# A change to a kernel

A Trainium2 kernel in raw Bass. Each change is traced through the code before it is run; then its result is given, and at the end why.

## The inputs

From the reference program:

~~~python
kernel_name = 'mk_gnn_preln_d4_gnn_r8_034a32'
~~~

The reference program's inputs, by name, type and shape:

~~~text
x: float32 [6250, 128]
src: int32 [100000]
dst: int32 [100000]
edge_attr_64: float32 [100000, 64]
edge_weight: float32 [100000]
edge_weight1: float32 [100000, 1]
L0_gnn_Wf1: float32 [1, 64]
L0_gnn_bf1: float32 [64]
L0_gnn_Wf2: float32 [64, 64]
L0_gnn_bf2: float32 [64]
L0_gnn_Wi1: float32 [128, 128]
L0_gnn_bi1: float32 [128]
L0_gnn_Wi2: float32 [128, 128]
L0_gnn_bi2: float32 [128]
L0_gnn_gamma: float32 [128]
L0_gnn_beta: float32 [128]
L0_gnn_mov_mean: float32 [128]
L0_gnn_mov_var: float32 [128]
L1_gnn_W: float32 [2, 128, 128]
L1_gnn_att_src: float32 [2, 128]
L1_gnn_att_dst: float32 [2, 128]
L1_gnn_bias: float32 [2, 128]
L1_gnn_gamma: float32 [2, 128]
L1_gnn_beta: float32 [2, 128]
L2_gnn_global_state: float32 [64]
L2_gnn_Wm1: float32 [128, 256]
L2_gnn_bm1: float32 [128]
L2_gnn_Wm2: float32 [128, 128]
L2_gnn_bm2: float32 [128]
L2_gnn_Wu1: float32 [128, 320]
L2_gnn_bu1: float32 [128]
L2_gnn_Wu2: float32 [128, 128]
L2_gnn_bu2: float32 [128]
L2_gnn_ln_g: float32 [128]
L2_gnn_ln_b: float32 [128]
L3_gnn_W: float32 [128, 128]
L3_gnn_att_src: float32 [8, 16]
L3_gnn_att_dst: float32 [8, 16]
L3_gnn_bias: float32 [128]
~~~

## The kernel

This version passes the check below. Parts that the changes do not touch are left out, as marked.

~~~python
from contextlib import ExitStack, contextmanager
import concourse.bass as bass
from concourse import mybir
F32 = mybir.dt.float32
I32 = mybir.dt.int32
BF16 = mybir.dt.bfloat16
ALU = mybir.AluOpType
ACT = mybir.ActivationFunctionType
AX = mybir.AxisListType
P = 128
N = 6250
E = 100000
# ... lines 13 to 19 left out
NBP = GN * NG
FULL = N // P
REST = N - FULL * P
EP, EC = 125, 800
G = 8
MAX_TILES = (E + NODE_TILES * (P - 1)) // P
NT = -(-MAX_TILES // (2 * G)) * 2 * G
ITERS = NT // (2 * G)
SLOTS = NT * P
NTP = NT + G
DEEP = 4
# ... lines 31 to 35 left out
RW = 72
R_DLOC, R_SRC, R_POS, R_W, R_SLOC = 64, 65, 66, 67, 68
# ... lines 38 to 45 left out
class Steps:
    def __init__(self, eng, sem, start=0):
        self.eng, self.sem, self.start, self.n = eng, sem, start, 0
    def then(self, ins):
        ins.then_inc(self.sem, 1)
        self.n += 1
        self.eng.wait_ge(self.sem, self.start + self.n)
def later(i):
    return not (isinstance(i, int) and i == 0)
def looped(eng, n, body):
    body(0, True)
    with eng.Fori(1, n) as i:
        body(i, False)
def gnn(nc, a, out):
    ctx = ExitStack()
    names = [0]
    def sem(name):
        names[0] += 1
        return nc.alloc_semaphore(name=f"{name}_{names[0]}")
    @contextmanager
    def stage_of_work():
        before = nc.snapshot_sems()
# ... lines 68 to 77 left out
    oh_d = dram("onehots", [NT // G, P, G * P])
    turned_d = dram("onehots_turned", [NT // G, P, G * P], BF16)
    tab_d = [dram(f"node_table{i}", [NBP * P, w]) for i, w in enumerate((D + 1, D + 1, D, D + 8))]
    with ctx:
# ... lines 82 to 84 left out
        iota_row = sb("iota_row", [P, P])
# ... lines 86 to 88 left out
        src_ix = sb("src_ix", [P, NT + DEEP * G], I32)
# ... lines 90 to 95 left out
        XI = sb("XI", [P, NBP, D])
# ... lines 97 to 151 left out
        def setup():
            arenas = [[t[:, :, :].rearrange("p b f -> p (b f)"), 0] for t in (Y, XI, H)]
# ... lines 154 to 206 left out
            with stage_of_work():
                attr_in, meta_in, scattered = ([sem(f"{n}{h}") for h in range(2)] for n in ("attr_in", "meta_in", "scattered"))
                tick, cleared, root_asked, root_done, chunk_ready, chunk_steps, x_in, msgs_padded = (
                    sem(n) for n in ("tick", "cleared", "root_asked", "root_done", "chunk_ready", "chunk_steps", "x_in",
                                     "msgs_padded"))
                attr_v = a["edge_attr_64"].rearrange("(p c) w -> p c w", c=EC)
                nodes_in = sem("nodes_in")
                consts, pads, edges_in, weights_in, filled, steps_v, steps_p = (
                    sem("consts"), sem("pads"), sem("edges_in"), sem("weights_in"), sem("filled"),
                    sem("steps_v"), sem("steps_p"))
                loop_a, loop_b, loop_c, counts_ready, offs_in_psum = (
                    sem(n) for n in ("loop_a", "loop_b", "loop_c", "counts_ready", "offs_in_psum"))
                filt_ready, cos_ready, upto_ready, upto_turned, reached_ready, tiles_counted = (
                    sem(n) for n in ("filt_ready", "cos_ready", "upto_ready", "upto_turned", "reached_ready", "tiles_counted"))
                tanh_ready, tanh_used = ([sem(f"{n}{h}") for h in range(2)] for n in ("tanh_ready", "tanh_used"))
                masked_s, slots_s, heads_in, att_ready, filter_taken = (
                    sem(n) for n in ("masked_s", "slots_s", "heads_in", "att_ready", "filter_taken"))
                wT_ready, wT_copied, cvec_ready, steps_a = sem("wT_ready"), sem("wT_copied"), sem("cvec_ready"), sem("steps_a")
                x_zero, bnv, bns = sem("x_zero"), sem("bnv"), sem("bns")
                NW = len(vec) + len(mat) + 7 + 9
                with nc.Block() as block:
                    @block.sync
                    def _(sp):
# ... lines 230 to 232 left out
                        sp.dma_start(wf1, a["L0_gnn_Wf1"].to_broadcast([P, NF])).then_inc(edges_in, 16)
                        sp.dma_start(bf1, a["L0_gnn_bf1"].unsqueeze(0).to_broadcast([P, NF])).then_inc(edges_in, 16)
                        sp.dma_start(bf2, a["L0_gnn_bf2"].unsqueeze(0).to_broadcast([P, NF])).then_inc(edges_in, 16)
                        sp.dma_start(wf2, a["L0_gnn_Wf2"].unsqueeze(0).to_broadcast([P, NF, NF])).then_inc(edges_in, 16)
                        for t, v in vec.values():
                            sp.dma_start(t[:, :], v.unsqueeze(0).to_broadcast([P, D])).then_inc(weights_in, 16)
# ... lines 239 to 253 left out
                        sp.dma_start(rec_d.rearrange("(k p j) w -> p k (j w)", p=P, j=G),
                                     pad_rec[:, :].unsqueeze(1).to_broadcast([P, NT // G, G * RW])).then_inc(filled, 16)
                        msg_v = msg_d.rearrange("(k p j) w -> p k (j w)", p=P, j=G)
                        scatter_rounds = EC // (2 * SC)
                        part = NT // G // scatter_rounds
                        left = NT // G - part * scatter_rounds
                        def pad_messages(k, n):
                            sp.dma_start(msg_v[:, bass.ds(k, n), :],
                                         pad_msg.unsqueeze(1).to_broadcast([P, n, G * MW])).then_inc(msgs_padded, 16)
                        def body(i, first):
                            if not first:
                                pad_messages(i * part, part)
                            for h in range(2):
                                if not first:
                                    sp.wait_ge(scattered[h], i * (16 * SC))
                                sp.dma_start(rec[h][:, :, 0:EA],
                                             attr_v[:, bass.ds((2 * i + h) * SC, SC), :]).then_inc(attr_in[h], 16)
                        looped(sp, scatter_rounds, body)
# ... lines 272 to 276 left out
                    def _(pool):
                        st = Steps(pool, steps_p)
                        st.then(pool.memset(ident[:, :], 0.0))
                        st.then(pool.affine_select(out=ident[:, :], in_=ident[:, :], compare_op=ALU.not_equal, fill=1.0,
                                                   base=0, pattern=[[-1, P]], channel_multiplier=1))
                        st.then(pool.tensor_copy(ident_b[:, :], ident[:, :]))
                        st.then(pool.memset(tri[:, :], 1.0))
                        st.then(pool.affine_select(out=tri[:, :], in_=tri[:, :], compare_op=ALU.is_gt, fill=0.0,
                                                   base=0, pattern=[[1, P]], channel_multiplier=-1))
                        st.then(pool.memset(ones[:, :], 1.0))
                        st.then(pool.memset(src_ix[:, NT:NT + DEEP * G], 0))
                        st.then(pool.iota(iota_row[:, :], [[1, P]], base=0, channel_multiplier=0,
                                          allow_small_or_imprecise_dtypes=True))
                        st.then(pool.iota(iota_t[:, :], [[1, NTP]], base=0, channel_multiplier=0,
                                          allow_small_or_imprecise_dtypes=True))
                        st.then(pool.memset(zero1[:, :], 0.0))
                        pool.sem_inc(consts, 1)
                        pr = pad_rec[:, :].rearrange("p (j w) -> p j w", w=RW)
                        pm = pad_msg[:, :].rearrange("p (j w) -> p j w", w=MW)
                        st.then(pool.memset(pad_rec[:, :], 0.0))
                        st.then(pool.memset(pad_msg[:, :], 0.0))
# ... lines 298 to 303 stand in the diff
                        pool.sem_inc(x_zero, 1)
                        c = D // 8
                        st.then(pool.memset(head_of[:, :], 1.0))
                        st.then(pool.affine_select(out=head_of[:, :], in_=head_of[:, :], compare_op=ALU.is_ge, fill=0.0,
                                                   base=0, pattern=[[-c, 8]], channel_multiplier=1))
                        st.then(pool.affine_select(out=head_of[:, :], in_=head_of[:, :], compare_op=ALU.is_ge, fill=0.0,
                                                   base=c - 1, pattern=[[c, 8]], channel_multiplier=-1))
                        pool.sem_inc(heads_in, 1)
                        def body(i, first):
                            for h in range(2):
                                pool.wait_ge(loop_b, i * 12 + 8)
                                nc.gpsimd.tensor_tensor(cums[h][:, 1, :], cums[h][:, 1, :], eqs[h][:, 1, :], ALU.mult).then_inc(masked_s, 1)
                                pool.wait_ge(masked_s, i * 2 + h + 1)
                                if not (first and h == 0):
                                    pool.wait_ge(slots_s, i * 2 + h)
                                nc.gpsimd.tensor_tensor(pos[1][:, 0:CH], pos[1][:, 0:CH], cums[h][:, 1, :], ALU.add) \
                                    .then_inc(slots_s, 1)
                        looped(pool, NB2 // 2, body)
                        pool.wait_ge(filled, 16)
                        with pool.Fori(0, EC // (2 * SC)) as i:
                            for h in range(2):
# ... lines 325 to 328 left out
                                for j in range(SC):
                                    pool.indirect_dma_start(rec_d, bass.IndirectOffsetOnAxis(ap=ixs[h][:, j:j + 1], axis=0),
# ... lines 331 to 334 left out
                    def _(pe):
                        pe.wait_ge(consts, 1)
                        def body(i, first, last=False):
                            for h in range(2):
                                pe.wait_ge(tanh_ready[h], i * 2 + 2)
                                for q in range(2):
                                    ins = nc.tensor.matmul(bank[6 + q][0:EP, 0:EC // 2], diag[h][0:EP, 0:EP],
                                                           th[h][:, q * (EC // 2):(q + 1) * (EC // 2)],
                                                           start=first and h == 0, stop=last and h == 1)
                                ins.then_inc(tanh_used[h], 1)
# ... lines 345 to 349 left out
                        body(0, True)
                        with pe.Fori(1, NF // 2 - 1) as i:
                            body(i, False)
                        body(NF // 2 - 1, False, True)
# ... lines 354 to 380 left out
                    def _(act):
                        st = Steps(act, steps_a)
                        act.wait_ge(filt_ready, 1)
                        def body(i, first):
                            for h in range(2):
                                if not first:
                                    act.wait_ge(tanh_used[h], i)
                                f = i * 2 + h
                                nc.scalar.activation(diag[h], ident[:, :], ACT.Copy, scale=wf2_sum[:, bass.ds(f, 1)]) \
                                    .then_inc(tanh_ready[h], 1)
                                nc.scalar.activation(th[h], wt, ACT.Tanh, bias=fbias[0:EP, bass.ds(f, 1)],
                                                     scale=fscale[0:EP, bass.ds(f, 1)]).then_inc(tanh_ready[h], 1)
                        looped(act, NF // 2, body)
                        st.then(nc.scalar.activation(cosine, cosine, ACT.Sin, bias=half_pi[0:EP, :], scale=-PI / CUTOFF))
# ... lines 395 to 400 left out
                        st.then(nc.scalar.copy(gs_b, gs_col[:, 0:1].to_broadcast([64, D])))
# ... lines 402 to 406 left out
                        def rounds(lo, hi):
                            def body(i, first):
                                for h in range(2):
                                    if first:
                                        act.wait_ge(cleared, 2)
                                    else:
                                        act.wait_ge(scattered[h], i * (16 * SC))
                                    nc.scalar.copy(rec[h][:, :, EA:EA + 5], meta[:, bass.ds((2 * i + h) * SC, SC), :]) \
                                        .then_inc(meta_in[h], 1)
                                    nc.scalar.copy(ixs[h], row[0][:, bass.ds((2 * i + h) * SC, SC)]).then_inc(meta_in[h], 1)
                            if lo == 0:
                                body(0, True)
                            with act.Fori(max(lo, 1), hi) as i:
                                body(i, False)
# ... lines 421 to 427 left out
                        st.then(nc.scalar.activation(bn_scale[:, :], bn_scale[:, :], ACT.Sqrt, bias=zero1[:, :]))
# ... lines 429 to 432 left out
                        nc.scalar.activation(var[:, :], var[:, :], ACT.Sqrt, bias=zero1[:, :]).then_inc(root_done, 1)
                        rounds(CHUNKS * CR - 2, CHUNKS * CR)
                    @block.vector
                    def _(dve):
                        v = nc.vector
                        st = Steps(dve, steps_v)
                        for h in range(2):
                            v.memset(rec[h][:, :, EA:RW], 0.0).then_inc(cleared, 1)
                        dve.wait_ge(nodes_in, 32)
                        dve.wait_ge(consts, 1)
                        for q in range(2):
# ... lines 444 to 446 left out
                            st.then(v.tensor_copy(meta[:, :, 4 * q:4 * q + 1], row[q][:, :].unsqueeze(2)))
                        st.then(v.tensor_copy(meta[:, :, 1:2], node[1].unsqueeze(2)))
                        def count_round(i, first):
                            for h in range(2):
                                for q in range(2):
                                    if not first:
                                        dve.wait_ge(loop_a, i * 4 + 2 * h + q - 3)
                                    b = i * 2 + h
                                    v.tensor_scalar(equal[2 * h + q], key[q], iota_row[0:EP, bass.ds(b, 1)], 0.0,
                                                    ALU.is_equal, ALU.add, accum_out=count[q][:, bass.ds(b, 1)]).then_inc(loop_a, 1)
                        looped(dve, NB2 // 2, count_round)
# ... lines 458 to 478 left out
                        def slot_round(i, c, count, base, helped):
                            at = bass.ds(c * CH, CH)
                            mine = slice(0, 1 if helped else 2)
                            def step(n, work):
                                for h in range(2):
                                    work(h, eqs[h], cums[h], bass.ds(i * 2 + h, 1))
                                dve.wait_ge(count, base + n)
                            def equal_to(h, eq, cum, b):
                                if helped and later(i):
                                    dve.wait_ge(slots_s, i * 2 + h - 1)
                                v.tensor_scalar(eq, keys[:, :, at], iota_row[0:EP, b], None, ALU.is_equal).then_inc(count, 1)
# ... lines 490 to 497 left out
                            def gather_slots(h, eq, cum, b):
                                v.tensor_tensor(slots[:, mine, at], slots[:, mine, at], cum[:, mine, :], ALU.add) \
                                    .then_inc(count, 1)
                                dve.wait_ge(count, base + 11 + h)
                            step(2, equal_to)
                            step(6, running_count)
                            step(8, carry_on)
                            step(10, mask)
                            step(12, gather_slots)
                        def slot_rows(c, then):
                            at = bass.ds(c * CH, CH)
# ... lines 509 to 516 left out
                            then(v.tensor_scalar(meta[:, at, 2:3], row[1][:, at].unsqueeze(2), 0.0, None, ALU.add))
# ... lines 518 to 520 left out
                        looped(dve, NB2 // 2 // unroll,
                               lambda i, first: [slot_round(i * unroll + k, 0, loop_b, (i * unroll + k) * 12, True)
# ... lines 523 to 529 left out
                        for q in range(2):
                            at = slice(q * (EC // 2), (q + 1) * (EC // 2))
                            st.then(v.scalar_tensor_tensor(meta[:, at, 3:4], bank[6 + q][0:EP, 0:EC // 2].unsqueeze(2),
# ... lines 533 to 586 left out
        class Dense:
            def __init__(self, work, roots=0, on_pool=None):
                steps, pool_steps, pool_done, asked, done = (
                    sem(n) for n in ("dense_steps", "pool_steps", "pool_done", "asked", "done"))
                self.pool_done, self.asked, self.done, self.n = pool_done, asked, done, 0
                with nc.Block() as block:
# ... lines 593 to 602 left out
                    def _(act):
                        for n in range(roots):
                            act.wait_ge(asked, n + 1)
                            nc.scalar.activation(var[:, :], var[:, :], ACT.Sqrt, bias=zero1[:, :]).then_inc(done, 1)
# ... lines 607 to 624 left out
        def node_product(srcs, ws, after, before=None, normed=None, cols=D, w2=None, bias=None, store=None,
                         behind=None):
            k = len(srcs)
            norm_done, ready, turned, turned_sb, in_hid, hid_ready, prod, taken, steps, stored = (
                sem(n) for n in ("norm_done", "ready", "turned", "turned_sb", "in_hid", "hid_ready", "prod", "taken", "steps", "stored"))
            turns = 2 if k == 1 else 1
            with nc.Block() as block:
# ... lines 632 to 662 left out
                def _(pe):
# ... lines 664 to 675 left out
                    def first(g):
# ... lines 677 to 683 left out
                    def last(g):
# ... lines 685 to 700 left out
                    for g in range(NG):
                        if w2 is not None:
                            first(g)
                        if g + 1 < NG:
                            turn(g + 1)
                        last(g)
                @block.scalar
                def _(act):
# ... lines 709 to 722 left out
                    for g in range(NG):
                        if normed and g + 2 < NG:
                            normed(g + 2).then_inc(norm_done, 1)
                        if w2 is not None:
# ... lines 727 to 729 left out
                            nc.scalar.activation(hid[:, :], bank[2][:, :], ACT.Relu, bias=bias[:, 0:1]).then_inc(hid_ready, 1)
                        if g + 1 < NG:
                            copy(g + 1)
        def softplus_product(src, w1, bias, w2, before, after):
            flat = [t[:, :, :].rearrange("p b f -> p (b f)") for t in (XI, Y)]
            words = GN * P
            ready, turned, turned_sb, in_hid, z_out, absolute, exps, logs, halves, prod, taken, steps = (
                sem(n) for n in ("ready", "turned", "turned_sb", "in_hid", "z_out", "absolute", "exps", "logs", "halves",
# ... lines 738 to 740 left out
            with nc.Block() as block:
                @block.vector
                def _(dve):
# ... lines 744 to 749 left out
                    for g in range(NG):
# ... lines 751 to 753 left out
                        v.tensor_scalar(flat[0][:, g * words:(g + 1) * words], bank[2 + g % 2][:, :], bias[:, 0:1], None,
# ... lines 755 to 792 left out
                def _(act):
# ... lines 794 to 799 left out
                    for g in range(NG):
# ... lines 801 to 804 left out
                        nc.scalar.activation(flat[1][:, g * words:(g + 1) * words], bank[2 + g % 2][:, :], ACT.Abs,
                                             bias=bias[:, 0:1]).then_inc(absolute, 1)
                    act.wait_ge(absolute, NG)
                    for n in range(2):
                        nc.scalar.activation(flat[1][:, half[n]], flat[1][:, half[n]], ACT.Exp, bias=zero1[:, :], scale=-1.0) \
                            .then_inc(exps, 1)
                    for n in range(2):
                        act.wait_ge(exps, n + 1)
                        nc.scalar.activation(flat[1][:, half[n]], flat[1][:, half[n]], ACT.Ln, bias=one1[:, :]).then_inc(logs, 1)
        one1 = sb("one1", [P, 1])
        HALVES = ROUNDS * DEEP
        Yflat = Y[:, :, :].rearrange("p b f -> p (b f)")
        oh = [Yflat[:, q * G * P:(q + 1) * G * P] for q in range(DEEP)]
        ohT = [oh[2 + h] for h in range(2)]
        ixr = [sb(f"ixr{q}", [P, G], I32) for q in range(DEEP)]
        ring = rows + [Yflat[:, 4 * G * P + h * G * AW:4 * G * P + (h + 1) * G * AW].rearrange("p (j w) -> p j w", j=G)
                       for h in range(DEEP - 2)]
        z = [sb(f"z{h}", [P, G, 8]) for h in range(2)]
        adc = sb("adc", [P, NBP * 48], BF16)
        turned_buf = sb("turned_buf", [P, DEEP * G * P // 2])
        words = G * P // 2
        ohbT = [turned_buf[:, q * words:(q + 1) * words].bitcast(BF16) for q in range(DEEP)]
        attrT = [turned_buf[0:EA, h * G * P:(h + 1) * G * P] for h in range(2)]
        pk = sb("pk", [P, G, 16])
        poolt, spt = sem("pool_tick"), sem("sync_tick")
# ... lines 830 to 838 stand in the diff
                tiles[0:1, bass.ds(n * G, G)], engines=[engine], min_val=0,
                max_val=(NODE_TILES - 1) * (AW if tiles is not tile_of_d else 1),
                skip_runtime_bounds_check_because="setup cuts them at NODE_TILES - 1")[1]
        def known(n, least):
            return not isinstance(n, int) or n >= least
        class Places:
            def __init__(self, sets, per_bank):
                self.sets, self.per_bank, self.banks = sets, per_bank, -(-G // per_bank)
            def at(self, q, j, w):
                b = 8 - self.sets * self.banks + q % self.sets * self.banks + j // self.per_bank
                return bank[b][:, j % self.per_bank * AW:j % self.per_bank * AW + w]
        two_sets, one_set = Places(2, 3), Places(1, 2)
        def sum_tiles(pe, n, q, places, onehots, messages, w, added):
            if known(n, places.sets):
                pe.wait_ge(added, (n - places.sets + 1) * G)
            for j in range(G):
                ins = nc.tensor.matmul(places.at(q, j, w), tiles_of_half(onehots)[:, j, :], messages[:, j, 0:w],
                                       start=True, stop=True)
            return ins
        def add_sums(dve, n, q, places, tiles, w, summed, signals, added):
            at = node_tiles(mybir.EngineType.DVE, tiles, n)
            dve.wait_ge(summed, signals)
            for j in range(G):
                acc = sums[j % 2][:, bass.ds(at[j], w)]
                if j >= 2 or known(n, 1):
                    dve.wait_ge(added, n * G + j - 1)
                nc.vector.tensor_tensor(acc, acc, places.at(q, j, w), ALU.add).then_inc(added, 1)
        def ahead(h):
            return (1, 0) if h == 0 else (0, 1)
        def layer0_dst_pass():
            rec_in, scaled, sent, kept, oh_out, turned_out = (
# ... lines 870 to 877 stand in the diff
                def _(sp):
                    def keep_onehots(i, h):
                        sp.wait_ge(oh_ready, 2 * i + h + 1)
                        sp.sem_inc(spt, 1)
                        sp.dma_start(oh_d[bass.ds(2 * i + h, 1)].rearrange("k p w -> (k p) w"), oh[h]) \
                            .then_inc(oh_out[h], 16)
                        sp.wait_ge(narrowed, 4 * i + 2 * h + 2)
                        sp.sem_inc(spt, 1)
                        sp.dma_start(turned_d[bass.ds(2 * i + h, 1)].rearrange("k p w -> (k p) w"), ohbT[h]) \
                            .then_inc(turned_out[h], 16)
                    def body(i, first):
                        for h in range(2):
                            if not first:
                                sp.wait_ge(kept[h], i)
                                sp.sem_inc(spt, 1)
                            sp.dma_start(recs[h][:, :, :].rearrange("p j w -> p (j w)"),
                                         rec_v[bass.ds(2 * i + h, 1)].rearrange("k p w -> (k p) w")).then_inc(rec_in[h], 16)
                            if h:
                                keep_onehots(i, 0)
                            elif not first:
                                keep_onehots(i - 1, 1)
                    looped(sp, ITERS, body)
                    keep_onehots(ITERS - 1, 1)
                    for h in range(2):
                        sp.wait_ge(oh_out[h], 16 * ITERS)
                        sp.wait_ge(turned_out[h], 16 * ITERS)
                @block.vector
                def _(dve):
                    def prepare(i, h):
                        t = i * 2 * G + h * G
# ... lines 908 to 917 stand in the diff
                            dve.wait_ge(sent[h], i * (16 * G))
                        nc.vector.tensor_copy(rows[h][:, :, D:D + 1], fields[:, bass.ds(t, G), R_SLOC - EA:R_SLOC - EA + 1]) \
                            .then_inc(scaled[h], 1)
                        nc.vector.tensor_copy(ixr[h][:, :].unsqueeze(2),
                                              fields[:, bass.ds(t, G), R_POS - EA:R_POS - EA + 1]) \
                            .then_inc(scaled[h], 1)
                        dve.wait_ge(pe_done, i * 2 + h + 2)
                        for n in range(2):
                            nc.vector.tensor_tensor(rows[h][:, 4 * n:4 * n + 4, 0:D],
                                                    bank[2 + n][:, :].rearrange("p (j f) -> p j f", f=D),
                                                    fields[:, bass.ds(t + 4 * n, 4), R_W - EA:R_W - EA + 1].to_broadcast([P, 4, D]),
                                                    ALU.mult).then_inc(scaled[h], 1)
                        dve.wait_ge(scaled[h], i * 4 + 4)
# ... lines 931 to 937 stand in the diff
                        for h in range(2):
                            nh, step = ahead(h)
                            if not (last and h == 1):
                                prepare(i + step, nh)
                            finish(i, h)
                    body(0, False)
                    with dve.Fori(1, ITERS - 1) as i:
                        body(i, False)
                    body(ITERS - 1, True)
                    for n in range(2):
                        dve.wait_ge(kept[n], ITERS)
                    nc.vector.tensor_copy(src_ix[:, 0:NT].unsqueeze(2), fields[:, :, 1:2])
                    nc.vector.tensor_tensor(X[:, :, :], X[:, :, :], per_col(bn_shift), ALU.add)
                @block.tensor
                def _(pe):
                    def turn(i, h):
                        pe.wait_ge(oh_ready, 2 * i + h + 1)
                        if later(i) or h:
                            pe.wait_ge(narrowed, i * 4 + 2 * h)
                        for j in range(G):
                            ins = nc.tensor.transpose(bank[j // 4][:, (j % 4) * P:(j % 4) * P + P],
                                                      tiles_of_half(oh[h])[:, j, :], ident[:, :])
                        return ins
                    def pick(i, h):
                        at = node_tiles(mybir.EngineType.PE, tile_of_d, 2 * i + h)
                        if later(i) or h:
                            pe.wait_ge(psum_free, i * 2 + h)
                        for j in range(G):
                            if j % 4 == 0:
                                pe.wait_ge(ohT_ready, i * 4 + 2 * h + j // 4 + 1)
                            ins = nc.tensor.matmul(bank[2 + j // 4][:, (j % 4) * P:(j % 4) * P + P],
                                                   ohT[h][:, j * P:j * P + P], Hflat[:, bass.ds(at[j] * AW, D)],
                                                   start=True, stop=True)
                        ins.then_inc(pe_done, 1)
                    turn(0, 0).then_inc(pe_done, 1)
                    def body(i, last):
                        for h in range(2):
                            nh, step = ahead(h)
                            if not (last and h == 1):
                                turn(i + step, nh)
                            pick(i, h)
                    body(0, False)
                    with pe.Fori(1, ITERS - 1) as i:
                        body(i, False)
                    body(ITERS - 1, True)
# ... lines 983 to 988 stand in the diff
                        act.wait_ge(pe_done, i * 2 + h + 1)
                        for n in range(2):
# ... lines 991 to 997 stand in the diff
                        for h in range(2):
                            pool.wait_ge(scaled[h], i * 4 + 4)
                            pool.sem_inc(poolt, 1)
                            for j in range(G):
                                pool.indirect_dma_start(
                                    msg_d, bass.IndirectOffsetOnAxis(ap=ixr[h][:, j:j + 1], axis=0),
                                    rows[h][:, j, 0:MW], None, bounds_check=SLOTS - 1, oob_is_err=False).then_inc(sent[h], 16)
                    for h in range(2):
                        pool.wait_ge(sent[h], 16 * G * ITERS)
        def layer0_src_pass():
            deep, oh_deep = 8, 4
            msg_in, apart, distance, oh_ready = ([sem(f"{n}{q}") for q in range(deep)] for n in
                                                 ("msg_in", "apart", "distance", "oh_ready"))
            summed, added, odd_cleared = sem("summed"), sem("added"), sem("odd_cleared")
            msg_v = msg_d.rearrange("(k p j) w -> k p (j w)", p=P, j=G)
            places = [XI[:, :, :].rearrange("p b f -> p (b f)"), edge_buf[:, :]]
            sent_msgs = [t[:, q * G * MW:(q + 1) * G * MW] for t in places for q in range(t.shape[1] // (G * MW))][0:deep]
            by_tile = [m.rearrange("p (j w) -> p j w", w=MW) for m in sent_msgs]
            onehots = [oh[q % oh_deep] for q in range(deep)]
            rounds = HALVES // deep
            with nc.Block() as block:
                @block.sync
                def _(sp):
                    def body(i, first):
                        for q in range(deep):
                            n = i * deep + q
                            if not first:
                                sp.wait_ge(summed, n - deep + 1)
                                sp.sem_inc(spt, 1)
                            sp.dma_start(sent_msgs[q], msg_v[bass.ds(n, 1)].rearrange("k p w -> (k p) w")) \
                                .then_inc(msg_in[q], 16)
                    looped(sp, rounds, body)
                @block.gpsimd
                def _(pool):
                    def body(i, first):
                        for q in range(deep):
                            n = i * deep + q
                            if known(n, oh_deep):
                                pool.wait_ge(summed, n - oh_deep + 1)
                                pool.sem_inc(poolt, 1)
                            pool.wait_ge(msg_in[q], i * 16 + 16)
                            pool.sem_inc(poolt, 1)
                            nc.gpsimd.tensor_tensor(tiles_of_half(onehots[q]), iota_row[:, :].unsqueeze(1).to_broadcast([P, G, P]),
                                                    by_tile[q][:, :, D:D + 1].to_broadcast([P, G, P]), ALU.subtract) \
                                .then_inc(apart[q], 1)
                    looped(pool, rounds, body)
                @block.scalar
                def _(act):
                    def body(i, first):
                        for q in range(deep):
                            act.wait_ge(apart[q], i + 1)
                            nc.scalar.activation(onehots[q], onehots[q], ACT.Abs, bias=zero1[:, :]).then_inc(distance[q], 1)
                            act.wait_ge(distance[q], i + 1)
                            nc.scalar.activation(onehots[q], onehots[q], ACT.Relu, bias=one1[:, :], scale=-1.0) \
                                .then_inc(oh_ready[q], 1)
                    looped(act, rounds, body)
                @block.vector
                def _(dve):
                    nc.vector.memset(H[:, :, :], 0.0).then_inc(odd_cleared, 1)
                    dve.wait_ge(odd_cleared, 1)
                    looped(dve, rounds, lambda i, first: [
# ... lines 1059 to 1061 left out
                def _(pe):
                    def body(i, first):
                        for q in range(deep):
                            n = i * deep + q
                            pe.wait_ge(oh_ready[q], i + 1)
                            sum_tiles(pe, n, q, two_sets, onehots[q], by_tile[q], D, added).then_inc(summed, 1)
                    looped(pe, rounds, body)
        def copy_index(r, q, ix_ready):
            nc.scalar.copy(ixr[q][:, :], src_ix[:, bass.ds((r * DEEP + q) * G, G)]).then_inc(ix_ready[q], 1)
        def gather_rows(pool, r, q, first, table, w, summed, signals, ix_ready, rows_in):
            if not first:
# ... lines 1073 to 1076 left out
            for j in range(G):
                pool.indirect_dma_start(ring[q][:, j, 0:w], None, table,
                                        bass.IndirectOffsetOnAxis(ap=ixr[q][:, j:j + 1], axis=0)).then_inc(rows_in[q], 16)
# ... lines 1080 to 1083 left out
        def each_half(eng, body):
            for q in range(DEEP):
                body(0, q, q)
            with eng.Fori(1, ROUNDS - 1) as r:
                for q in range(DEEP):
                    body(r, q, r * DEEP + q)
            for q in range(DEEP):
                body(ROUNDS - 1, q, (ROUNDS - 1) * DEEP + q)
        def exists(n):
            return not isinstance(n, int) or n < HALVES
        def gat_pass(table, heads, meanwhile):
# ... lines 1095 to 1100 left out
            maxed, reduced, asked, exped, parts_ready, sums_cleared = (
                sem(n) for n in ("maxed", "reduced", "asked", "exped", "parts_ready", "sums_cleared"))
            def bounds_and_parts(dve, v, then):
# ... lines 1104 to 1109 left out
                then(v.tensor_tensor(bound, ad, gmax_all[:, 0:heads].unsqueeze(1).to_broadcast([P, NBP, heads]), ALU.add))
# ... lines 1111 to 1121 left out
            rows_in, ix_ready, oh_in, turned_in = ([sem(f"{n}{q}") for q in range(DEEP)] for n in
                                                   ("rows_in", "ix_ready", "oh_in", "turned_in"))
            pe_done, logits, probs, msg_ready, zst, added, node_steps = (
                sem(n) for n in ("pe_done", "logits", "probs", "msg_ready", "zst", "added", "node_steps"))
            with nc.Block() as block:
                @block.sync
                def _(sp):
                    def load(r, q, n):
                        if isinstance(n, int) and n == 2:
                            sp.wait_ge(parts_ready, 1)
                        if known(n, DEEP):
                            sp.wait_ge(pe_done, n - DEEP + 1)
                            sp.sem_inc(spt, 1)
                        sp.dma_start(ohbT[q], turned_d[bass.ds(n, 1)].rearrange("k p w -> (k p) w")).then_inc(turned_in[q], 16)
                        if known(n, DEEP):
                            sp.wait_ge(pe_done, n - DEEP + 2)
                            sp.sem_inc(spt, 1)
                        sp.dma_start(oh[q], oh_d[bass.ds(n, 1)].rearrange("k p w -> (k p) w")).then_inc(oh_in[q], 16)
                    each_half(sp, load)
                @block.gpsimd
                def _(pool):
                    pool.wait_ge(maxed, 1)
                    pool.partition_all_reduce(gmax_all[:, 0:heads], gmax[:, 0:heads], P, bass.bass_isa.ReduceOp.max) \
                        .then_inc(reduced, 1)
                    looped(pool, ROUNDS, lambda r, first: [gather_rows(pool, r, q, first, table, w, pe_done, 2, ix_ready, rows_in)
                                                           for q in range(DEEP)])
                @block.vector
                def _(dve):
# ... lines 1150 to 1154 left out
                    def half(r, q, n):
                        dve.wait_ge(rows_in[q], r * (16 * G) + 16 * G)
                        if not known(n, 1):
                            dve.wait_ge(pe_done, 1)
# ... lines 1159 to 1169 left out
                        if known(n, 1):
                            add_sums(dve, n - 1, q - 1, two_sets, acc_of_d, w, pe_done, n + 1, added)
                        if heads > 1:
                            dve.wait_ge(probs, n + 1)
                            split = "p j (k c) -> p j k c"
                            nc.vector.tensor_tensor(ring[q][:, :, 0:D].rearrange(split, c=c),
                                                    ring[q][:, :, 0:D].rearrange(split, c=c),
                                                    ring[q][:, :, D:w].unsqueeze(3).to_broadcast([P, G, heads, c]),
                                                    ALU.mult).then_inc(msg_ready, 1)
                    each_half(dve, half)
                    add_sums(dve, HALVES - 1, DEEP - 1, two_sets, acc_of_d, w, pe_done, HALVES + 1, added)
                @block.scalar
                def _(act):
                    for q in range(DEEP):
                        copy_index(0, q, ix_ready)
                    nc.scalar.copy(ACC[:, :, :], zero1[:, :].unsqueeze(2).to_broadcast([P, NBP, AW])).then_inc(sums_cleared, 1)
                    act.wait_ge(asked, 1)
                    nc.scalar.activation(ps_self, ps_self, ACT.Exp, bias=zero1[:, :]).then_inc(exped, 1)
                    def half(r, q, n):
                        act.wait_ge(logits, n + 1)
                        nc.scalar.activation(ring[q][:, :, D:w], z[q % 2][:, :, 0:heads], ACT.Exp, bias=zero1[:, :]) \
                            .then_inc(probs, 1)
                        if heads == 1:
                            act.wait_ge(probs, n + 1)
                            for j in range(G):
                                ins = nc.scalar.activation(ring[q][:, j, 0:D], ring[q][:, j, 0:D], ACT.Copy,
                                                           scale=ring[q][:, j, D:D + 1])
# ... lines 1197 to 1200 left out
                def _(pe):
                    def pick(r, q, n):
                        at = node_tiles(mybir.EngineType.PE, tile_of_d, n)
                        pe.wait_ge(turned_in[q], r * 16 + 16)
                        for j in range(G):
                            ins = nc.tensor.matmul(picks(q)[:, j * 6 * heads:(j + 1) * 6 * heads],
                                                   ohbT[q][:, j * P:j * P + P], adc[:, bass.ds(at[j] * (6 * heads), 6 * heads)],
# ... lines 1208 to 1211 left out
                    pick(0, 1, 1).then_inc(pe_done, 1)
                    def half(r, q, n):
# ... lines 1214 to 1218 left out
                        sum_tiles(pe, n, q, two_sets, oh[q], ring[q], w, added).then_inc(pe_done, 1)
                    each_half(pe, half)
        def mlp_pass(table, meanwhile):
            w = D + 1
            rows_in, ix_ready, ones_in, oh_in = ([sem(f"{n}{q}") for q in range(DEEP)] for n in
                                                 ("rows_in", "ix_ready", "ones_in", "oh_in"))
            rec_in = [sem(f"rec_in{h}") for h in range(2)]
            pe_tick, node_steps = sem("pe_tick"), sem("node_steps")
            first_turn, edge_done, at_ready, added_rows, hid_ready, summed, added = (
                sem(n) for n in ("first_turn", "edge_done", "at_ready", "added_rows", "hid_ready", "summed", "added"))
            rec_v = rec_d.rearrange("(k p j) w -> k p (j w)", p=P, j=G)
            with nc.Block() as block:
# ... lines 1231 to 1235 left out
                def _(sp):
                    def load(r, q, n):
# ... lines 1238 to 1241 left out
                        sp.dma_start(recs[h][:, :, :].rearrange("p j w -> p (j w)"),
                                     rec_v[bass.ds(n, 1)].rearrange("k p w -> (k p) w")).then_inc(rec_in[h], 16)
# ... lines 1244 to 1246 left out
                        sp.dma_start(oh[q], oh_d[bass.ds(n, 1)].rearrange("k p w -> (k p) w")).then_inc(oh_in[q], 16)
# ... lines 1248 to 1287 left out
                def _(pe):
# ... lines 1289 to 1312 left out
                    def half(r, q, n):
# ... lines 1314 to 1319 left out
                        sum_tiles(pe, n, q, one_set, oh[q], ring[q], w, added).then_inc(summed, 1)
                    each_half(pe, half)
        def gat_product(l, heads, table, addends, normed, before=None):
# ... lines 1323 to 1354 left out
        def norm_into_x(t, gamma):
            norm_done, steps, asked, done = (sem(n) for n in ("norm_done", "steps", "asked", "done"))
            with nc.Block() as block:
                @block.scalar
                def _(act):
# ... lines 1360 to 1362 left out
                    nc.scalar.activation(var[:, :], var[:, :], ACT.Sqrt, bias=zero1[:, :]).then_inc(done, 1)
# ... lines 1364 to 1397 left out
        for l in range(2):
            with stage_of_work():
# ... lines 1400 to 1406 left out
                weights_in_den = sem("weights_in_den")
# ... lines 1408 to 1468 left out
        with stage_of_work():
            gat_product(2, 8, tab_d[3], [(X, vec["L3_gnn_bias"][0])], relu_norm_x)
            gat_pass(tab_d[3], 8, lambda v, then: self_loops(v, then, 8))
            den_ready, written, steps, pool_steps = (sem(n) for n in ("den_ready", "written", "steps", "pool_steps"))
            parts = [slice(n * GN * 3, (n + 1) * GN * 3) for n in range(3)] + [slice(GN * 9, NBP)]
            part_ready = [sem(f"part_ready{n}") for n in range(4)]
# ... lines 1475 to 1516 left out
~~~

## The check

Each version is built for the chip and then run in the instruction-level simulator with its race detector on. The run must end, and the outputs must be finite and agree with the reference within bounds. A version can fail by a data race, a semaphore race, a deadlock, NaN or inf, wrong values, a read of memory that it has not written, or a refusal by the build. The simulator fills memory that was never written with NaN and refuses most reads of bytes that still belong to an earlier tile.

## Change 1, to the kernel above

~~~diff
--- before.py
+++ after.py
@@ -298,6 +298,8 @@
                         st.then(pool.memset(pr[:, :, R_DLOC:R_DLOC + 1], -1.0))
                         st.then(pool.memset(pr[:, :, R_SLOC:R_SLOC + 1], -1.0))
                         st.then(pool.memset(pr[:, :, R_POS:R_POS + 1], float(SKIP)))
+                        st.then(pool.iota(pr[:, :, R_SRC:R_SRC + 1], [[1, G], [1, 1]], base=0, channel_multiplier=G,
+                                          allow_small_or_imprecise_dtypes=True))
                         st.then(pool.memset(pm[:, :, D:D + 1], -1.0))
                         pool.sem_inc(pads, 1)
                         st.then(pool.memset(X[:, :, :], 0.0))
@@ -830,9 +832,6 @@
         Hflat = H[:, :, :].rearrange("p b w -> p (b w)")
         def tiles_of_half(t):
             return t.rearrange("p (j n) -> p j n", j=G)
-        def onehot(h, loc):
-            return nc.vector.tensor_tensor(tiles_of_half(oh[h]), iota_row[:, :].unsqueeze(1).to_broadcast([P, G, P]),
-                                           loc.to_broadcast([P, G, P]), ALU.is_equal)
         sums = [ACC[:, :, :].rearrange("p b w -> p (b w)"), Hflat]
         def node_tiles(engine, tiles, n):
             return nc.values_load_multi_w_load_instructions(
@@ -870,8 +869,9 @@
                 [sem(f"{n}{h}") for h in range(2)] for n in ("rec_in", "scaled", "sent", "kept", "oh_out", "turned_out"))
             oh_ready, pe_done, ohT_ready, narrowed, psum_free = (
                 sem(n) for n in ("oh_ready", "pe_done", "ohT_ready", "narrowed", "psum_free"))
-            cleared = sem("cleared")
-            fields = XI[:, :, :].rearrange("p b f -> p (b f)")[:, 0:NT * 5].rearrange("p (t k) -> p t k", k=5)
+            cleared, ones_set, distance = sem("cleared"), sem("ones_set"), sem("distance")
+            dlocs = XI[:, :, :].rearrange("p b f -> p (b f)")[:, 0:NT * 5]
+            fields = dlocs.rearrange("p (t k) -> p t k", k=5)
             rec_v = rec_d.rearrange("(k p j) w -> k p (j w)", p=P, j=G)
             with nc.Block() as block:
                 @block.sync
@@ -908,10 +908,6 @@
                         dve.wait_ge(rec_in[h], i * 16 + 16)
                         nc.vector.tensor_copy(fields[:, bass.ds(t, G), :], recs[h][:, :, EA:EA + 5]).then_inc(kept[h], 1)
                         dve.wait_ge(kept[h], i + 1)
-                        if later(i):
-                            dve.wait_ge(pe_done, i * 2 + h - 1)
-                            dve.wait_ge(oh_out[h], i * 16)
-                        onehot(h, fields[:, bass.ds(t, G), 0:1]).then_inc(oh_ready, 1)
                     def finish(i, h):
                         t = i * 2 * G + h * G
                         if later(i):
@@ -931,7 +927,7 @@
                         dve.sem_inc(psum_free, 1)
                     for h in range(2):
                         nc.vector.memset(rows[h][:, :, D:D + 8], 0.0).then_inc(cleared, 1)
-                    nc.vector.memset(one1[:, :], 1.0)
+                    nc.vector.memset(one1[:, :], 1.0).then_inc(ones_set, 1)
                     dve.wait_ge(cleared, 2)
                     prepare(0, 0)
                     def body(i, last):
@@ -983,6 +979,17 @@
                 @block.scalar
                 def _(act):
                     nc.scalar.copy(ACC[:, :, :], zero1[:, :].unsqueeze(2).to_broadcast([P, NBP, AW]))
+                    def make_onehot(i, h):
+                        act.wait_ge(kept[h], i + 1)
+                        if later(i):
+                            act.wait_ge(pe_done, i * 2 + h - 1)
+                            act.wait_ge(oh_out[h], i * 16)
+                        for j in range(G):
+                            ins = nc.scalar.activation(oh[h][:, j * P:j * P + P], iota_row[:, :], ACT.Abs, scale=-1.0,
+                                                       bias=dlocs[:, bass.ds(((i * 2 + h) * G + j) * 5, 1)])
+                        ins.then_inc(distance, 1)
+                        act.wait_ge(distance, i * 2 + h + 1)
+                        nc.scalar.activation(oh[h], oh[h], ACT.Relu, bias=one1[:, :], scale=-1.0).then_inc(oh_ready, 1)
                     def copy_turned(i, h):
                         if later(i):
                             act.wait_ge(turned_out[h], i * 16)
@@ -991,7 +998,18 @@
                             at = slice(n * 512, n * 512 + 512)
                             nc.scalar.copy(ohT[h][:, at], bank[n][:, :]).then_inc(ohT_ready, 1)
                             nc.scalar.copy(ohbT[h][:, at], bank[n][:, :]).then_inc(narrowed, 1)
-                    looped(act, ITERS, lambda i, first: [copy_turned(i, h) for h in range(2)])
+                    act.wait_ge(ones_set, 1)
+                    make_onehot(0, 0)
+                    def body(i, last):
+                        for h in range(2):
+                            nh, step = ahead(h)
+                            if not (last and h == 1):
+                                make_onehot(i + step, nh)
+                            copy_turned(i, h)
+                    body(0, False)
+                    with act.Fori(1, ITERS - 1) as i:
+                        body(i, False)
+                    body(ITERS - 1, True)
                 @block.gpsimd
                 def _(pool):
                     with pool.Fori(0, ITERS) as i:
~~~

### Trace

1. The hunks, in order.
 - Setup, Pool: a new `iota` writes column `R_SRC` (65) of `pr`, a view of `pad_rec`, with value p*8+j.
 - The helper `onehot(h, loc)` is removed.
 - `layer0_dst_pass` gains semaphores `ones_set` and `distance`. `dlocs` is the flat `XI` slice and `fields` is now a view of it.
 - DVE `prepare` loses two waits (`pe_done`, `oh_out[h]`) and the `is_equal` write of `oh[h]` that incremented `oh_ready`.
 - The `one1` memset increments `ones_set`.
 - ACT gains `make_onehot`: eight Abs into `oh[h]`, then one Relu that increments `oh_ready`.
 - ACT's `looped` copy loop becomes the staggered body used by PE and DVE.

2. The pad iota. The output is `[P, G, 1]` with pattern `[[1, G], [1, 1]]`, so the shapes match. Values run from 0 to 127*8+7 = 1023, exact in fp32. The earlier memset of `pad_rec` completes first through `st.then`, and `pads` is incremented only after the iota's own `st.then`. `Steps` counts itself, so no constant shifts. The bytes are ordered.

3. Can the new source indices hurt? They reach `src_ix` through `fields[:, :, 1:2]` and select gather rows of `node_table` with NBP*P rows. The nodes alone number 6250, so 1023 is in bounds. The pad's dloc stays -1, so its one-hot row is zero whatever finite row is gathered. The remaining question is whether rows 0 to 1023 are all written and finite. The table stores are left out. N = 6250 exceeds 1023, so in a block-major layout these are all real nodes. In a partition-major layout some could be filler rows, and `X` is memset to 0 over its whole extent. No printed line shows an unwritten row. For attention, a pad's probability is exp of another ordinary node's logit without its destination term. That is the same sort of number as row 0 gave, and it is multiplied by zero. Small residual risk.

4. Removed helper. The only printed call is in `prepare`, removed too. The source pass builds its one-hots on Pool and ACT, and the other passes load `oh[q]` from `oh_d`.

5. Arithmetic of `make_onehot`. The Trainium skill's ScalarE page gives `func(scale * in + bias)`, so Abs yields |dloc - n| and Relu with scale -1, bias 1 yields max(0, 1-|dloc-n|). For dloc = 5: n = 5 gives 1, n = 4 gives 0. For a pad, |-1-n| = n+1 is at least 1, giving 0. Integers are exact. Abs is given on that page as a filler function of the table sets. Operands are SBUF with a `[P,1]` bias, legal for ACT, and a register-offset bias already appears as `fbias[0:EP, bass.ds(f, 1)]`.

6. Bias index. Field 0 of tile t sits at t*5, with t = i*16 + h*8 + j. The code has `((i * 2 + h) * G + j) * 5`. For i=1, h=1, j=3: (3*8+3)*5 = 135, and t = 27 gives 135. They agree. The last trip gives (NT-1)*5, inside `NT * 5`.

7. Who writes what ACT reads? DVE's copy into `fields` increments `kept[h]`, and `act.wait_ge(kept[h], i + 1)` follows trip i of that half. `fields` slots are never rewritten in the pass. `one1` is covered by `act.wait_ge(ones_set, 1)`. `iota_row` comes from setup and is not rewritten.

8. Within ACT, do eight Abs with one increment suffice? The increment is on the eighth. ScalarE's queue is strict FIFO by the skill. The seven earlier writes come from the same streaming engine ahead of it, to disjoint columns, and the Relu waits on `distance`. Calls run (0,0), (0,1), (1,0), ..., so the count after (i,h) is 2i+h+1, exactly the wait. The source pass's Abs/Relu pair waits the same way, one Abs each. If completion is in queue order, the increment covers all eight; the skill does state FIFO for this queue.

9. Overwriting `oh[h]` on the next trip. Readers are PE's `turn(i-1,h)` and the DMA to `oh_d`. `pe_done` is 1 after `turn(0,0)` and 2i+h+2 after `pick(i,h)`. `turn(i,h)` stands ahead of the pick with value 2i+h+1. Hence `turn(i-1,h)` is covered at 2i+h-1, the value waited for. For i=1, h=0: wait 1, the first turn. For i=1, h=1: wait 2, `pick(0,0)`, after `turn(0,1)`. The DMA is covered by `oh_out[h] >= 16i`, the full sum of i transfers. Only one such transfer per half can be in flight, since the next needs the next Relu. The previous Relu is ordered through `oh_ready` and the turn.

10. What did the removed DVE waits also protect? `prepare` now writes only `fields`, guarded by `rec_in`. `recs[h]` reuse is guarded by SP on `kept[h]`. `finish` waits on `sent` and on `pe_done >= 2i+h+2`, stronger than the removed value. The DVE never touches `oh`. DVE may run ahead, but `finish` holds it to one half ahead. Nothing is left bare.

11. Deadlock, first trips. ACT: make(0,0), make(0,1), copy(0,0), make(1,0), copy(0,1), make(1,1), copy(1,0). DVE: prepare(0,0), prepare(0,1), finish(0,0), prepare(1,0), finish(0,1).
 - make(0,1) needs `kept[1] >= 1`, hence recs[1], which SP loads before `keep_onehots(0,0)`.
 - copy(0,0) needs `pe_done` 1: turn(0,0).
 - PE's turn(0,1) needs `oh_ready` 2, issued before copy(0,0), and `narrowed` 2 from copy(0,0). pick(0,0) then gives `pe_done` 2.
 - finish(0,0) proceeds, then prepare(1,0). Its record load stands after `keep_onehots(0,0)`, which needs `narrowed` 2. That comes from copy(0,0), earlier on ACT.
 - make(1,0) needs `pe_done` 1 and `oh_out[0]` 16: available.
 - copy(0,1) needs `pe_done` 2: available, independent of make(1,1).
 - make(1,1) needs recs[1] of trip 1, after `keep_onehots(0,1)`, which needs `narrowed` 4 from copy(0,1), already earlier on ACT.

12. Middle trip i=5: make(6,0) precedes copy(5,1). It needs `kept[0]` 7, so prepare(6,0), after finish(5,0), which needs `pe_done` 12 = pick(5,0), fed by copy(5,0), earlier on ACT. Its record load follows `keep_onehots(5,0)`, needing `narrowed` 22, also copy(5,0). `pe_done` 11 is pick(4,1), already past. No cycle. pick(5,0) needs `psum_free` 10, from finish(4,1), earlier on DVE. Last trip: at h=1 `make_onehot` is skipped, as are PE's turn and DVE's prepare. Each half is made once, so `oh_ready` ends at 2*ITERS, as `keep_onehots(ITERS - 1, 1)` needs.

13. `copy_turned` keeps its waits, and its copies keep the order (0,0), (0,1), (1,0). So `narrowed` and `ohT_ready` keep their meaning. It is called with i an integer 0 first, so `later` works, and with ITERS-1 last. `oh_ready` and `distance` have a single incrementer each, so no wait can be met by a different increment.

14. Weighing. The riskiest new access is the ACT overwrite of `oh[h]` against PE and the outgoing DMA, closed by `act.wait_ge(pe_done, i * 2 + h - 1)` and `act.wait_ge(oh_out[h], i * 16)`. Residual risk lies in the unseen table stores and in the eight Abs with one increment. The forecast is that the version passes.

Verdict before the run: it passes the check (chance of passing: 88 in 100).

### Result

The version passed the check. It also gave the right result on a Trainium2 chip.

## Why change 1 passed

A near version failed with a data race:

~~~text
RaceCondition: Single-core race (core 0)
READ(XI_12) without proper synchronization with prior op WRITE(XI_12) which is DVE instruction #1843, but this READ is only synchronized with DVE instructions through #1841.
Prior Instruction I-1966 : DVE TensorCopy wait:S[rec_in0_127]>=16 out=[dt.float32@XI_12_set:[[6656, 128], [1, 40]]] in=[dt.float32@edge_buf_14_set+2240:[[3328, 128], [72, 8], [1, 5]]]  update:S[kept0_133]++1
Current Instruction I-1969 : DVE TensorCopy out=[dt.float32@edge_buf_14_set+128:[[3328, 128], [136, 8]]] in=[dt.float32@XI_12_set+4:[[6656, 128], [5, 8]]]  update:S[scaled0_129]++1
~~~

From that version to this one:

~~~diff
--- before.py
+++ after.py
@@ -908,4 +908,5 @@
                         dve.wait_ge(rec_in[h], i * 16 + 16)
                         nc.vector.tensor_copy(fields[:, bass.ds(t, G), :], recs[h][:, :, EA:EA + 5]).then_inc(kept[h], 1)
+                        dve.wait_ge(kept[h], i + 1)
                     def finish(i, h):
                         t = i * 2 * G + h * G
~~~

The likeliest break is inside the DVE. `prepare` writes `fields`, and `finish` reads it: `fields[:, bass.ds(t, G), R_SLOC - EA:R_SLOC - EA + 1]`. With the `is_equal` one-hot gone, the kept `dve.wait_ge(kept[h], i + 1)` looks idle, since ACT has its own `act.wait_ge(kept[h], i + 1)`. Yet it still orders that same-engine read.

The near version lacks only this wait. Its message names the pair. I-1966 writes `XI_12` `[1, 40]` and increments `kept0`. I-1969 reads `XI_12_set+4` with `[5, 8]`, field 4 of eight tiles, and increments `scaled0`, which is the first copy of `finish(0, 0)`. `dve.wait_ge(pe_done, i * 2 + h + 2)` would cover the write through ACT and PE, but it stands after that copy and the `ixr` copy.

The deciding rule is in the message (the read is synchronized only through #1841) and in the Trainium skill's VectorE page: DRAIN does not make a same-engine read-after-write safe. What the near version gives on a chip is not run. In the kernel before the change the same wait served both the one-hot and `finish`.

The new ACT accesses are held by `act.wait_ge(kept[h], i + 1)`, `act.wait_ge(ones_set, 1)`, `act.wait_ge(pe_done, i * 2 + h - 1)`, `act.wait_ge(oh_out[h], i * 16)` and the wait on `distance`.

The trace in hindsight. The forecast was right. Steps 7, 9, 11 and 12 carried it; their recounted values hold, among them 2i+h-1, `narrowed` 22 and `pe_done` 12. Step 10 has a gap: it treats the writes of `fields` as guarded by `rec_in` and never pairs them with the reads in `finish`, so the DVE's `kept` wait goes unnamed. Step 14 then ranks the overwrite of `oh[h]` as riskiest. Step 3 rested on table stores that are left out and a guess about filler rows; the pass and the chip run settle that doubt for these inputs. Step 8 left completion order conditional; the checker accepted one increment for eight Abs, and the chip result was right.

To carry over. When the visible consumer after a same-engine VectorE wait moves to another engine, look for later VectorE reads of the same bytes before calling that wait spare, and check whether any other wait stands before the first of them.
